# A change to a kernel

A Trainium2 kernel in Tile. Each change is traced through the code before it is run; then its result is given, and at the end why.

## The inputs

From the reference program:

~~~python
kernel_name = 'mk_sandwich_d1_jaxref_r8_e9f66d'
~~~

The reference program's inputs, by name, type and shape:

~~~text
L0_attn_x: float32 [1, 2048, 256]
L0_attn_wq_codes: float32 [256, 2048]
L0_attn_wq_scales: float32 [8, 2048]
L0_attn_bq: float32 [2048]
L0_attn_wk_codes: float32 [256, 2048]
L0_attn_wk_scales: float32 [8, 2048]
L0_attn_bk: float32 [2048]
L0_attn_wv_codes: float32 [256, 2048]
L0_attn_wv_scales: float32 [8, 2048]
L0_attn_bv: float32 [2048]
L0_attn_wo_codes: float32 [2048, 256]
L0_attn_wo_scales: float32 [64, 256]
L0_attn_bo: float32 [256]
L0_ffn_Wr: float32 [256, 8]
L0_ffn_Wg: float32 [8, 256, 176]
L0_ffn_Wu: float32 [8, 256, 176]
L0_ffn_Wd: float32 [8, 176, 256]
~~~

## The kernel

This version passes the check below.

~~~python
from contextlib import ExitStack
import concourse.bass as bass
import concourse.tile as tile
from concourse import bass_isa, mybir
from concourse.masks import make_identity
from concourse._compat import with_exitstack
F32 = mybir.dt.float32
F32R = mybir.dt.float32r
BF = mybir.dt.bfloat16
HP = mybir.dt.float16
I32 = mybir.dt.int32
U32 = mybir.dt.uint32
AF = mybir.ActivationFunctionType
ALU = mybir.AluOpType
AX = mybir.AxisListType
PSUM = bass.MemoryType.PSUM
DRAM = bass.MemoryType.DRAM
S = 2048
D = 256
NH = 16
F = NH * 128
NT = S // 128
E = 8
I = 176
EI = E * I
NCH = EI // 128
EPS = 1e-5
ISQ = 1.0 / 128.0 ** 0.5
XS = 1024.0
PS = 16384.0
@with_exitstack
def sandwich(
    ctx: ExitStack,
    tc: tile.TileContext,
    x: bass.AP,
    wq_codes: bass.AP,
    wq_scales: bass.AP,
    bq: bass.AP,
    wk_codes: bass.AP,
    wk_scales: bass.AP,
    bk: bass.AP,
    wv_codes: bass.AP,
    wv_scales: bass.AP,
    bv: bass.AP,
    wo_codes: bass.AP,
    wo_scales: bass.AP,
    bo: bass.AP,
    wr: bass.AP,
    wg: bass.AP,
    wu: bass.AP,
    wd: bass.AP,
    sel: bass.AP,
    out: bass.AP,
):
    nc = tc.nc
    const = ctx.enter_context(tc.tile_pool(name="const", bufs=1))
    dram = ctx.enter_context(tc.tile_pool(name="dram", bufs=1, space=DRAM))
    ot_d = [dram.tile([128, NH, 2, 512], HP, name=f"ot_d{b}") for b in range(4)]
    nhalf = const.tile([128, 4], F32)
    nc.gpsimd.memset(nhalf, -0.5)
    bqT = const.tile([128, NH], F32)
    bkT = const.tile([128, NH], F32)
    sig = const.tile([128, 4], F32)
    def rstd_of(mv, n, pool):
        v = pool.tile([128, n], F32, name="ln_v")
        nc.vector.tensor_scalar(v, mv[:, :, 1], EPS, None, ALU.add)
        r = pool.tile([128, n], F32, name="ln_r")
        nc.gpsimd.tensor_tensor(r, v, nhalf[:, :n], ALU.pow)
        return r
    small = ctx.enter_context(tc.tile_pool(name="small", bufs=4))
    attn_ctx = ExitStack()
    xpool = attn_ctx.enter_context(tc.tile_pool(name="xT", bufs=1))
    xnT = xpool.tile([128, NT, 4, 128], HP)
    wpool = attn_ctx.enter_context(tc.tile_pool(name="w", bufs=2))
    stage = attn_ctx.enter_context(tc.tile_pool(name="stage", bufs=1))
    def load_w(g, which, stage):
        codes, scales = {
            "q": (wq_codes, wq_scales),
            "k": (wk_codes, wk_scales),
            "v": (wv_codes, wv_scales),
        }[which]
        cols = bass.ts(g, 512)
        sc = stage.tile([128, 2, 512], F32, name="st_s")
        sv = scales.rearrange("(kc b) n -> b kc n", b=4)
        for b in range(4):
            nc.gpsimd.dma_start(
                out=sc[32 * b : 32 * b + 32],
                in_=sv[b : b + 1, :, cols].to_broadcast([32, 2, 512]),
            )
        cd = stage.tile([128, 2, 512], F32, name="st_c")
        nc.gpsimd.dma_start(
            out=cd, in_=codes.rearrange("(kc p) n -> p kc n", p=128)[:, :, cols]
        )
        if which == "v":
            nc.gpsimd.tensor_scalar(sc, sc, sig[:, 1:2], 1.0, ALU.mult, ALU.mult)
        else:
            nc.gpsimd.tensor_scalar(sc, sc, 1.0 / XS, 1.0, ALU.mult, ALU.mult)
        w = wpool.tile([128, 2, 512], BF, name="w" + which)
        nc.gpsimd.tensor_tensor(w, cd, sc, ALU.mult)
        return w
    W = {}
    def get_w(g, pool):
        if g < NH // 4 and g not in W:
            W[g] = {w: load_w(g, w, pool) for w in ("k", "q", "v")}
    psS = attn_ctx.enter_context(tc.tile_pool(name="psS", bufs=3, space=PSUM))
    psA = attn_ctx.enter_context(tc.tile_pool(name="psA", bufs=1, space=PSUM))
    kqv = attn_ctx.enter_context(tc.tile_pool(name="kqv", bufs=2))
    soft = attn_ctx.enter_context(tc.tile_pool(name="soft", bufs=2))
    with tc.tile_pool(name="start", bufs=2) as st:
        smax = st.tile([128, 128], F32, bufs=1)
        nc.scalar.dma_start(
            out=smax, in_=wv_scales.rearrange("b (c n) -> (b c) n", n=128)
        )
        xv = x.rearrange("b (c t p) d -> p (b c) t d", p=128, t=4)
        xts = []
        for c in range(4):
            xt = st.tile([128, 4, D], F32, name="xt")
            nc.sync.dma_start(out=xt, in_=xv[:, c])
            xts.append(xt)
            if c == 0:
                nc.scalar.dma_start(out=bqT, in_=bq.rearrange("(h p) -> p h", p=128))
                nc.scalar.dma_start(out=bkT, in_=bk.rearrange("(h p) -> p h", p=128))
                sm = st.tile([128, 4], F32, bufs=1)
                nc.vector.tensor_reduce(sm[:, 0:1], smax, AX.X, ALU.max)
                nc.vector.tensor_scalar(sm[:, 1:2], sm[:, 0:1], 1e-30, None, ALU.max)
                nc.gpsimd.partition_all_reduce(
                    sm[:, 2:3], sm[:, 1:2], 128, bass_isa.ReduceOp.max
                )
                nc.vector.tensor_scalar(
                    sm.bitcast(I32)[:, 3:4],
                    sm.bitcast(I32)[:, 2:3],
                    0x7F800000,
                    None,
                    ALU.bitwise_and,
                )
                nc.vector.tensor_scalar(
                    sig[:, 2:3], sm[:, 3:4], 0.125, None, ALU.mult
                )
                nc.vector.reciprocal(sig[:, 0:1], sig[:, 2:3])
                nc.vector.tensor_scalar(
                    sig[:, 1:2], sig[:, 0:1], 1.0 / XS, None, ALU.mult
                )
            mv = st.tile([128, 4, 2], F32, name="mv")
            for t in range(4):
                bs = st.tile([128, 6], F32, name="bs", bufs=4)
                nc.vector.bn_stats(bs, xt[:, t, :])
                nc.vector.bn_aggr(mv[:, t, :], bs)
            r = rstd_of(mv, 4, st)
            r2 = st.tile([128, 4], F32, name="r2")
            nc.vector.tensor_scalar(r2, r, XS, None, ALU.mult)
            xn = st.tile([128, 4, D], F32, name="xn")
            for t in range(4):
                nc.vector.tensor_scalar(
                    xn[:, t, :], xt[:, t, :], mv[:, t, 0:1], r2[:, t : t + 1],
                    ALU.subtract, ALU.mult,
                )
            xhl = st.tile([128, 4, 2, D], HP, name="xhl")
            nc.scalar.copy(xhl[:, :, 0, :], xn)
            nc.vector.tensor_tensor(xhl[:, :, 1, :], xn, xhl[:, :, 0, :], ALU.subtract)
            nc.sync.dma_start_transpose(
                out=xnT[:, 4 * c : 4 * c + 4].rearrange("p t j q -> p (t j) q"),
                in_=xhl.rearrange("p t l d -> p (t l d)"),
            )
        get_w(0, st)
    pt = attn_ctx.enter_context(tc.tile_pool(name="pt", bufs=2))
    K = {}
    Q = {}
    V = {}
    def proj_qk(which, h, b):
        w = W[h // 4][which]
        bias = (bqT if which == "q" else bkT)[:, h : h + 1]
        ps = psA.tile([128, 512], F32, name="pj")
        col = bass.ts(h % 4, 128)
        n = 0
        for kc in range(2):
            for hl in range(2):
                nc.tensor.matmul(
                    ps, w[:, kc, col], xnT[:, 4 * b : 4 * b + 4, hl * 2 + kc, :],
                    start=(n == 0), stop=(n == 3),
                )
                n += 1
        t = kqv.tile([128, 2, 512], F32R, name=which + "T", bufs=8 if which == "k" else 2)
        nc.scalar.activation(t[:, 0, :], ps, AF.Identity, bias=bias)
        nc.vector.scalar_tensor_tensor(
            t[:, 1, :], ps, bias, t[:, 0, :].bitcast(F32), ALU.add, ALU.subtract
        )
        (Q if which == "q" else K)[(h, b)] = t
    def proj_v(p, t0, n):
        w = W[p // 2]["v"]
        col = bass.ts(p % 2, 256)
        ps = psA.tile([128, 512], F32, name="pj")
        for j in range(n):
            i = 0
            for kc in range(2):
                for hl in range(2):
                    nc.tensor.matmul(
                        ps[:, bass.ts(j, 256)], xnT[:, t0 + j, hl * 2 + kc, :],
                        w[:, kc, col], start=(i == 0), stop=(i == 3),
                    )
                    i += 1
        if t0 % 4 == 0:
            V[(p, t0 // 4)] = kqv.tile([128, 2, 4, 256], HP, name="v", bufs=7)
        v = V[(p, t0 // 4)]
        sl = slice(t0 % 4, t0 % 4 + n)
        psv = ps[:, : n * 256].rearrange("p (t d) -> p t d", d=256)
        nc.scalar.copy(v[:, 0, sl, :], psv)
        nc.vector.tensor_tensor(v[:, 1, sl, :], psv, v[:, 0, sl, :], ALU.subtract)
    PT = {}
    def scores_half(h, t, half, m):
        q = Q[(h, t // 4)]
        qc = bass.ts(t % 4, 128)
        s = psS.tile([128, 2, 512], F32, name="s")
        for j in range(2):
            k = K[(h, 2 * half + j)]
            nc.tensor.matmul(s[:, j, :], q[:, 0, qc], k[:, 0, :], start=True, stop=False)
            nc.tensor.matmul(s[:, j, :], q[:, 0, qc], k[:, 1, :], start=False, stop=False)
        for j in range(2):
            k = K[(h, 2 * half + j)]
            nc.tensor.matmul(s[:, j, :], q[:, 1, qc], k[:, 0, :], start=False, stop=True)
        nc.vector.tensor_reduce(
            m[:, half : half + 1], s.rearrange("p a b -> p (a b)"), AX.X, ALU.max
        )
        return s
    def negmax(m):
        nc.vector.tensor_scalar(
            m[:, 2:3], m[:, 0:1], m[:, 1:2], -ISQ, ALU.max, ALU.mult
        )
    def softmax(h, t, ss, m):
        p = soft.tile([128, S], F32, name="p")
        for half in range(2):
            nc.scalar.activation(
                p[:, bass.ts(half, 1024)], ss[half].rearrange("p a b -> p (a b)"),
                AF.Exp, bias=m[:, 2:3], scale=ISQ, accum_out=m[:, 3 + half : 4 + half],
            )
        return p
    def high_part(h, t, m, p):
        nc.vector.tensor_scalar(
            m[:, 5:6], m[:, 3:4], m[:, 4:5], 1.0 / PS, ALU.add, ALU.mult
        )
        nc.vector.reciprocal(m[:, 6:7], m[:, 5:6])
        hl = soft.tile([128, 2, S], HP, name="hl")
        nc.scalar.activation(hl[:, 0, :], p, AF.Copy, scale=m[:, 6:7])
        if t % 4 == 0:
            PT[(h, t // 4)] = pt.tile([128, 4, 32, 128], HP, name="pt")
        nc.sync.dma_start_transpose(
            out=PT[(h, t // 4)][:, t % 4, 0:16, :], in_=hl[:, 0, :]
        )
        return hl
    def low_part(h, t, m, p, hl, half):
        c = bass.ts(half, 1024)
        nc.vector.scalar_tensor_tensor(
            hl[:, 1, c], p[:, c], m[:, 6:7], hl[:, 0, c], ALU.mult, ALU.subtract
        )
        if half == 1:
            nc.sync.dma_start_transpose(
                out=PT[(h, t // 4)][:, t % 4, 16:32, :], in_=hl[:, 1, :]
            )
    pvps = {}
    def pv_part(h, b, c0, c1):
        d = PT[(h, b)]
        if c0 == 0:
            pvps[(h, b)] = psA.tile([128, 512], F32, name="pv")
        ps = pvps[(h, b)]
        dc = bass.ts(h % 2, 128)
        for c in range(c0, c1):
            v = V[(h // 2, c // 4)]
            vh, vl = v[:, 0, c % 4, dc], v[:, 1, c % 4, dc]
            nc.tensor.matmul(ps, vh, d[:, :, c, :], start=(c == 0), stop=False)
            nc.tensor.matmul(ps, vh, d[:, :, 16 + c, :], start=False, stop=False)
            nc.tensor.matmul(ps, vl, d[:, :, c, :], start=False, stop=(c == 15))
        if c1 == 16:
            o = soft.tile([128, 2, 512], HP, name="o")
            nc.scalar.activation(o[:, 0, :], ps, AF.Copy, scale=1.0 / PS)
            nc.vector.scalar_tensor_tensor(
                o[:, 1, :], ps, 1.0 / PS, o[:, 0, :], ALU.mult, ALU.subtract
            )
            nc.gpsimd.dma_start(out=ot_d[b][:, h], in_=o)
    proj_qk("q", 0, 0)
    for b in range(4):
        proj_qk("k", 0, b)
    for u in range(2):
        proj_v(0, 2 * u, 2)
    FILL = {0: ("q", 0, 1), 2: ("k", 1, 0), 4: ("q", 0, 2), 6: ("k", 1, 1),
            8: ("q", 0, 3), 10: ("k", 1, 2), 12: ("q", 1, 0), 14: ("k", 1, 3)}
    LAG = 6
    NS = NH * NT
    prev = None
    for g in range(NS + LAG + 4):
        h, t = divmod(g, NT)
        pvb, pvq = divmod(g - LAG, 4)
        pvh, pvb = divmod(pvb, 4)
        do_pv = 0 <= g - LAG < NS
        ss = []
        if g < NS:
            m = small.tile([128, 8], F32, name="m")
            for half in range(2):
                ss.append(scores_half(h, t, half, m))
        if do_pv:
            pv_part(pvh, pvb, 4 * pvq, 4 * pvq + 4)
        if g < NS:
            negmax(m)
        if prev is not None:
            low_part(*prev, 0)
        if g < NS:
            p = softmax(h, t, ss, m)
            if t in FILL:
                kind, dh, b = FILL[t]
                if h + dh < NH:
                    proj_qk(kind, h + dh, b)
            if h == 0 and t < 6:
                proj_v(0, 4 + 2 * t, 2)
            elif h % 2 == 0 and t in (3, 5, 7, 8) and h > 0:
                proj_v(h // 2, 12 + (3, 5, 7, 8).index(t), 1)
            elif h % 2 == 0 and t in (9, 11, 13, 15) and h + 2 < NH:
                proj_v(h // 2 + 1, (t - 9) // 2, 1)
            elif h % 2 == 1 and t % 2 == 1 and h + 1 < NH:
                proj_v((h + 1) // 2, 4 + t // 2, 1)
        cur = None
        if g < NS:
            cur = (h, t, m, p, high_part(h, t, m, p))
        if prev is not None:
            low_part(*prev, 1)
        prev = cur
        if g < NS:
            if t == 8 and h % 4 == 0:
                get_w(h // 4 + 1, stage)
    attn_ctx.close()
    tw = ctx.enter_context(tc.tile_pool(name="tw", bufs=1))
    ident = tw.tile([128, 128], F32)
    make_identity(nc, ident)
    ident_h = tw.tile([128, 128], HP)
    nc.vector.tensor_copy(ident_h, ident)
    iota8 = tw.tile([128, 8], F32)
    nc.gpsimd.iota(iota8, [[1, 8]], base=0, channel_multiplier=0,
                   allow_small_or_imprecise_dtypes=True)
    crow = tw.tile([128, D], F32)
    wo = tw.tile([128, NH, D], BF)
    gw = tw.tile([128, 2, 2, EI], F32R)
    uw = tw.tile([128, 2, 2, EI], F32R)
    dw = tw.tile([128, 2, NCH, D], F32R)
    rw = tw.tile([128, 2, 2, E], F32R)
    selt = tw.tile([16, EI], HP)
    x1 = tw.tile([128, NT, D], F32)
    nc.scalar.dma_start(out=selt, in_=sel)
    p_gu = ctx.enter_context(tc.tile_pool(name="p_gu", bufs=2, space=PSUM))
    p_c = ctx.enter_context(tc.tile_pool(name="p_c", bufs=1, space=PSUM))
    p_d = ctx.enter_context(tc.tile_pool(name="p_d", bufs=1, space=PSUM))
    p_t = ctx.enter_context(tc.tile_pool(name="p_t", bufs=1, space=PSUM))
    with tc.tile_pool(name="tw0", bufs=1) as t0:
        scb = t0.tile([128, NH, D], F32)
        cdo = t0.tile([128, NH, D], F32)
        so = wo_scales.rearrange("(h b) n -> b h n", b=4)
        for b in range(4):
            nc.scalar.dma_start(
                out=scb[32 * b : 32 * b + 32],
                in_=so[b : b + 1].to_broadcast([32, NH, D]),
            )
        nc.sync.dma_start(out=cdo, in_=wo_codes.rearrange("(h p) n -> p h n", p=128))
        for hh in range(4):
            sl = slice(4 * hh, 4 * hh + 4)
            nc.vector.tensor_tensor(wo[:, sl], cdo[:, sl], scb[:, sl], ALU.mult)
        bvT = t0.tile([128, NH], F32)
        nc.scalar.dma_start(out=bvT, in_=bv.rearrange("(h p) -> p h", p=128))
        bob = t0.tile([128, D], F32)
        nc.scalar.dma_start(out=bob, in_=bo.partition_broadcast(128))
        bv3 = t0.tile([128, NH, 3], BF)
        res = t0.tile([128, 2, NH], F32)
        nc.vector.tensor_copy(bv3[:, :, 0], bvT)
        nc.vector.tensor_tensor(res[:, 0], bvT, bv3[:, :, 0], ALU.subtract)
        nc.vector.tensor_copy(bv3[:, :, 1], res[:, 0])
        nc.vector.tensor_tensor(res[:, 1], res[:, 0], bv3[:, :, 1], ALU.subtract)
        nc.vector.tensor_copy(bv3[:, :, 2], res[:, 1])
        pb = p_t.tile([128, 512], F32, name="tp")
        for h in range(NH):
            nc.tensor.matmul(
                pb[:3, :D], bv3[:, h, :], wo[:, h, :], start=(h == 0), stop=(h == NH - 1)
            )
        b3 = t0.tile([3, D], F32)
        nc.vector.tensor_copy(b3, pb[:3, :D])
        one3 = t0.tile([3, 128], F32)
        nc.gpsimd.memset(one3, 1.0)
        pb2 = p_t.tile([128, 512], F32, name="tp")
        nc.tensor.matmul(pb2[:, :D], one3, b3, start=True, stop=True)
        nc.vector.tensor_tensor(crow, pb2[:, :D], bob, ALU.add)
    with tc.tile_pool(name="tw1", bufs=1) as t1:
        for src, dst in ((wg, gw), (wu, uw)):
            stg = t1.tile([128, 2, EI], F32, name="stg")
            for kc in range(2):
                nc.scalar.dma_start(
                    out=stg[:, kc].rearrange("p (e i) -> p e i", e=E),
                    in_=src.rearrange("e (kc p) i -> kc p e i", p=128)[kc],
                )
                nc.scalar.copy(dst[:, 0, kc], stg[:, kc])
                nc.vector.tensor_tensor(
                    dst[:, 1, kc], stg[:, kc], dst[:, 0, kc].bitcast(F32), ALU.subtract
                )
        stg = t1.tile([128, NCH, D], F32, name="stg")
        nc.scalar.dma_start(
            out=stg, in_=wd.rearrange("e i d -> (e i) d").rearrange("(c p) d -> p c d", p=128)
        )
        nc.scalar.copy(dw[:, 0], stg)
        nc.vector.tensor_tensor(dw[:, 1], stg, dw[:, 0].bitcast(F32), ALU.subtract)
        rst = t1.tile([128, 2, E], F32)
        nc.scalar.dma_start(out=rst, in_=wr.rearrange("(kc p) e -> p kc e", p=128))
        nc.vector.tensor_copy(rw[:, 0], rst)
        nc.vector.tensor_tensor(rw[:, 1], rst, rw[:, 0].bitcast(F32), ALU.subtract)
    tp = ctx.enter_context(tc.tile_pool(name="tp", bufs=2))
    hpool = ctx.enter_context(tc.tile_pool(name="hp", bufs=3))
    XT = {}
    CT = {}
    def out_proj(b):
        oin = []
        for j in range(4):
            oi = tp.tile([128, 4, 2, 512], HP, name="oi", bufs=4)
            nc.sync.dma_start(out=oi, in_=ot_d[b][:, 4 * j : 4 * j + 4])
            oin.append(oi)
        xt = tp.tile([128, 4, D], F32, name="xt")
        nc.sync.dma_start(
            out=xt, in_=x.rearrange("b (c t p) d -> p (b c) t d", p=128, t=4)[:, b]
        )
        at = tp.tile([128, 4, D], F32, name="at", bufs=1)
        mv = tp.tile([128, 4, 2], F32, name="mv")
        for t in range(4):
            ps = p_t.tile([128, 512], F32, name="tp")
            n = 0
            for h in range(NH):
                for hl in range(2):
                    nc.tensor.matmul(
                        ps[:, :D], oin[h // 4][:, h % 4, hl, bass.ts(t, 128)], wo[:, h, :],
                        start=(n == 0), stop=(n == 2 * NH - 1),
                    )
                    n += 1
            nc.vector.scalar_tensor_tensor(
                at[:, t, :], ps[:, :D], sig[:, 2:3], crow, ALU.mult, ALU.add
            )
            bs = tp.tile([128, 6], F32, name="bs", bufs=4)
            nc.vector.bn_stats(bs, at[:, t, :])
            nc.vector.bn_aggr(mv[:, t, :], bs)
        r = rstd_of(mv, 4, tp)
        mv2 = tp.tile([128, 4, 2], F32, name="mv2")
        for t in range(4):
            x1t = x1[:, 4 * b + t, :]
            nc.vector.tensor_scalar(
                at[:, t, :], at[:, t, :], mv[:, t, 0:1], r[:, t : t + 1],
                ALU.subtract, ALU.mult,
            )
            nc.vector.tensor_tensor(x1t, at[:, t, :], xt[:, t, :], ALU.add)
            bs = tp.tile([128, 6], F32, name="bs", bufs=4)
            nc.vector.bn_stats(bs, x1t)
            nc.vector.bn_aggr(mv2[:, t, :], bs)
        r2 = rstd_of(mv2, 4, tp)
        xn = tp.tile([128, 4, D], F32, name="xn2", bufs=1)
        xT = tp.tile([128, 2, 2, 512], F32R, name="xT")
        for t in range(4):
            nc.vector.tensor_scalar(
                xn[:, t, :], x1[:, 4 * b + t, :], mv2[:, t, 0:1], r2[:, t : t + 1],
                ALU.subtract, ALU.mult,
            )
        for kc in range(2):
            ps = p_t.tile([128, 512], F32, name="tp")
            for t in range(4):
                nc.tensor.transpose(ps[:, bass.ts(t, 128)], xn[:, t, bass.ts(kc, 128)], ident)
            nc.scalar.copy(xT[:, 0, kc], ps)
            nc.vector.tensor_tensor(
                xT[:, 1, kc], ps, xT[:, 0, kc].bitcast(F32), ALU.subtract
            )
        XT[b] = xT
        ps = p_t.tile([128, 512], F32, name="tp")
        for t in range(4):
            n = 0
            tc_ = bass.ts(t, 128)
            for kc in range(2):
                for a, w in ((0, 0), (0, 1), (1, 0)):
                    nc.tensor.matmul(
                        ps[:, 8 * t : 8 * t + 8], xT[:, a, kc, tc_], rw[:, w, kc, :],
                        start=(n == 0), stop=(n == 5),
                    )
                    n += 1
        lg = tp.tile([128, 4, 8], F32, name="lg")
        nc.vector.tensor_copy(lg, ps[:, :32].rearrange("p (t e) -> p t e", e=8))
        mx = tp.tile([128, 4, 8], F32, name="mx")
        ix = tp.tile([128, 4, 8], U32, name="ix")
        for t in range(4):
            nc.vector.max(mx[:, t, :], lg[:, t, :])
            nc.vector.max_index(ix[:, t, :], mx[:, t, :], lg[:, t, :])
        ixf = tp.tile([128, 4, 2], F32, name="ixf")
        nc.vector.tensor_copy(ixf, ix[:, :, 0:2])
        w12 = tp.tile([128, 4, 2], F32, name="w12")
        d12 = tp.tile([128, 4, 2], F32, name="d12")
        nc.vector.tensor_tensor(d12[:, :, 0], mx[:, :, 0], mx[:, :, 1], ALU.subtract)
        nc.vector.tensor_tensor(d12[:, :, 1], mx[:, :, 1], mx[:, :, 0], ALU.subtract)
        nc.scalar.activation(w12, d12, AF.Sigmoid)
        cw = tp.tile([128, 4, 2, 8], F32, name="cw")
        chl = tp.tile([128, 4, 16], HP, name="chl")
        for t in range(4):
            for j in range(2):
                nc.vector.tensor_scalar(
                    cw[:, t, j, :], iota8, ixf[:, t, j : j + 1], w12[:, t, j : j + 1],
                    ALU.is_equal, ALU.mult,
                )
        c32 = tp.tile([128, 4, 8], F32, name="c32")
        nc.vector.tensor_tensor(c32, cw[:, :, 0, :], cw[:, :, 1, :], ALU.add)
        nc.vector.tensor_scalar(c32, c32, 4096.0, None, ALU.mult)
        nc.vector.tensor_copy(chl[:, :, 0:8], c32)
        nc.vector.tensor_tensor(chl[:, :, 8:16], c32, chl[:, :, 0:8], ALU.subtract)
        pc = p_t.tile([16, 512], HP, name="tp")
        for t in range(4):
            nc.tensor.transpose(pc[:, bass.ts(t, 128)], chl[:, t, :], ident_h)
        cT = tp.tile([16, 512], HP, name="cT")
        nc.vector.tensor_copy(cT, pc)
        CT[b] = cT
    def ffn(b, mid):
        xT, cT = XT[b], CT[b]
        dps = p_d.tile([128, 4, D], F32, name="dps")
        hs = {}
        def down(c):
            hh = hs.pop(c)
            for t in range(4):
                tc_ = bass.ts(t, 128)
                nc.tensor.matmul(dps[:, t, :], hh[:, 0, tc_], dw[:, 0, c], start=(c == 0 and t % 2 == 0), stop=False)
                nc.tensor.matmul(dps[:, t, :], hh[:, 0, tc_], dw[:, 1, c], start=False, stop=False)
                nc.tensor.matmul(dps[:, t, :], hh[:, 1, tc_], dw[:, 0, c], start=False, stop=(c == NCH - 1 and t % 2 == 1))
        for c in range(NCH):
            cs = bass.ts(c, 128)
            pss = []
            for nm, w in (("g", gw), ("u", uw)):
                ps = p_gu.tile([128, 512], F32, name=nm)
                n = 0
                for kc in range(2):
                    for a, wl in ((0, 0), (1, 0), (0, 1)):
                        nc.tensor.matmul(
                            ps, w[:, wl, kc, cs], xT[:, a, kc, :],
                            start=(n == 0), stop=(n == 5),
                        )
                        n += 1
                pss.append(ps)
            pc = p_c.tile([128, 512], F32, name="c")
            nc.tensor.matmul(pc, selt[:, cs], cT, start=True, stop=True)
            sg = hpool.tile([128, 512], F32, name="sg")
            nc.scalar.activation(sg, pss[0], AF.Sigmoid)
            cu = hpool.tile([128, 512], F32, name="cu")
            nc.scalar.copy(cu, pc)
            nc.vector.tensor_tensor(sg, sg, pss[0], ALU.mult)
            nc.vector.tensor_tensor(cu, cu, pss[1], ALU.mult)
            nc.vector.tensor_tensor(sg, sg, cu, ALU.mult)
            hh = hpool.tile([128, 2, 512], F32R, name="hh")
            nc.scalar.copy(hh[:, 0], sg)
            nc.vector.tensor_tensor(hh[:, 1], sg, hh[:, 0].bitcast(F32), ALU.subtract)
            hs[c] = hh
            if c == 4 and mid is not None:
                mid()
            if c >= 2:
                down(c - 2)
        down(NCH - 2)
        down(NCH - 1)
        y = tp.tile([128, 4, D], F32, name="y")
        nc.scalar.copy(y, dps)
        mv = tp.tile([128, 4, 2], F32, name="mv")
        for t in range(4):
            bs = tp.tile([128, 6], F32, name="bs", bufs=4)
            nc.vector.bn_stats(bs, y[:, t, :])
            nc.vector.bn_aggr(mv[:, t, :], bs)
        r = rstd_of(mv, 4, tp)
        for t in range(4):
            nc.vector.tensor_scalar(
                y[:, t, :], y[:, t, :], mv[:, t, 0:1], r[:, t : t + 1],
                ALU.subtract, ALU.mult,
            )
        nc.vector.tensor_tensor(y, y, x1[:, 4 * b : 4 * b + 4, :], ALU.add)
        nc.sync.dma_start(
            out=out.rearrange("b (c t p) d -> p (b c) t d", p=128, t=4)[:, b], in_=y
        )
    out_proj(0)
    out_proj(1)
    for b in range(4):
        ffn(b, (lambda b=b: out_proj(b + 2)) if b < 2 else None)
_INS = [
    "L0_attn_x", "L0_attn_wq_codes", "L0_attn_wq_scales", "L0_attn_bq",
    "L0_attn_wk_codes", "L0_attn_wk_scales", "L0_attn_bk",
    "L0_attn_wv_codes", "L0_attn_wv_scales", "L0_attn_bv",
    "L0_attn_wo_codes", "L0_attn_wo_scales", "L0_attn_bo",
    "L0_ffn_Wr", "L0_ffn_Wg", "L0_ffn_Wu", "L0_ffn_Wd",
]
def kernel(**inputs):
    import numpy as np
    import concourse.bacc as bacc
    from concourse.bass_utils import run_bass_kernel_spmd
    nc = bacc.Bacc("TRN2", target_bir_lowering=False, num_devices=1)
    arrays, args = {}, []
    def add(name, a):
        a = np.ascontiguousarray(a)
        arrays[name] = a
        args.append(
            nc.dram_tensor(name, a.shape, mybir.dt.from_np(a.dtype), kind="ExternalInput").ap()
        )
    for name in _INS:
        add(f"in_{name}", inputs[name])
    sel = np.zeros((16, EI), np.float16)
    for e in range(E):
        sel[e, e * I : (e + 1) * I] = 2.0 ** -12
        sel[8 + e, e * I : (e + 1) * I] = 2.0 ** -12
    add("const_sel", sel)
    args.append(nc.dram_tensor("out_0", (1, S, D), F32, kind="ExternalOutput").ap())
    with tile.TileContext(nc) as tc:
        sandwich(tc, *args)
    r = run_bass_kernel_spmd(nc, [arrays], core_ids=[0])
    return r.results[0]["out_0"]
~~~

## The check

Each version is built for the chip and then run in the instruction-level simulator with its race detector on. The run must end, and the outputs must be finite and agree with the reference within bounds. A version can fail by a data race, a semaphore race, a deadlock, NaN or inf, wrong values, a read of memory that it has not written, or a refusal by the build. The simulator fills memory that was never written with NaN and refuses most reads of bytes that still belong to an earlier tile. Tile gives a tile its slot at its first write; tiles of one tag take their slots in the order in which the code first writes them, while other ready work may be reordered; a deadlock over slots is found when the kernel is built.

## Change 1, to the kernel above

~~~diff
--- before.py
+++ after.py
@@ -450,7 +450,7 @@
             nc.vector.bn_aggr(mv2[:, t, :], bs)
         r2 = rstd_of(mv2, 4, tp)
         xn = tp.tile([128, 4, D], F32, name="xn2", bufs=1)
-        xT = tp.tile([128, 2, 2, 512], F32R, name="xT")
+        xT = tp.tile([128, 2, 2, 512], F32R, name="xT", bufs=3)
         for t in range(4):
             nc.vector.tensor_scalar(
                 xn[:, t, :], x1[:, 4 * b + t, :], mv2[:, t, 0:1], r2[:, t : t + 1],
@@ -602,6 +602,7 @@
     add("const_sel", sel)
     args.append(nc.dram_tensor("out_0", (1, S, D), F32, kind="ExternalOutput").ap())
     with tile.TileContext(nc) as tc:
-        sandwich(tc, *args)
+        with tc.manual_schedule():
+            sandwich(tc, *args)
     r = run_bass_kernel_spmd(nc, [arrays], core_ids=[0])
     return r.results[0]["out_0"]
~~~

### Trace

1. Hunks. Hunk 1: tag "xT" in pool `tp` goes from 2 to 3 slots of 2·2·512·4 = 8192 B per partition. Hunk 2: the whole body is built under `with tc.manual_schedule():`. No operand, index or PSUM tile changes, but the rule that orders instructions does.

2. Space for hunk 1, in bytes per partition during the tail.
   - const 192 and small 128.
   - `tw`: 512 + 256 + 32 + 1024 + 8192 + 3·22528 + 128 + 2816 + 16384 = 96928.
   - `tp`: oi 32768, xt 8192, at 4096, xn2 4096, xT 24576, cT 2048, y 8192, small statistics and router tiles 2368; total 86336.
   - `hp`: 3·(2048 + 2048 + 4096) = 24576.

   The total is 208160. The Trainium skill's SBUF page gives about 208 KiB usable, so about 4,600 B remain. `tw0` and `tw1` close before `tp` opens. The third slot fits.

3. Meaning of hunk 2. The body of `manual_schedule` is not printed. Its name says the written order is kept and the priority scheduler no longer moves ready work. Semaphores and slot waits still come from tile accesses. The question is then whether every slot wait can be met with each engine running in written order.

4. Attention, `pt` with 2 slots. At g=8 `high_part` starts block 2, which takes block 0's slot. Block 0 is read by `pv_part` at g=6..9, so its last read is written later, at g=9. The waiting instruction is a DMA on Sync. PE at g=9 needs psS slots freed by `softmax` of g=8, which stands on ScalarE before any wait on that DMA. Block 0's transposes were issued by g=4. With one queue per engine, PE passes and Sync resumes. A strictly global in-order slot allocator would already stop here.

5. Other attention tags. V has 7 slots: the eighth live tile is requested at t=3 of an even head, and V(p,0) is last read at t=2 (lag 6), so it is free. Q has 2 slots: q(0,2) is written at t=4 and q(0,0) is last used at t=3. K has 8: K(2,0) at g=18 follows head 0's last scores at g=15. W has 2: W[2] is loaded at h=4, t=8, after W[0]'s last projection in head 3. None of these blocks.

6. Tail, tag xT. `out_proj(0)` and `out_proj(1)` fill two slots. `ffn(0, mid)` calls `out_proj(2)` at c=4, while `xT[:, a, kc, :]` of block 0 is still read for c=5..10 (NCH = 1408/128 = 11). With three slots the new xT takes a free one. At `ffn(1)`, `out_proj(3)` takes block 0's slot, whose readers are all earlier. Closed by `bufs=3`.

7. Does the same hold for cT? `cT = tp.tile([16, 512], HP, name="cT")` keeps the pool's `bufs=2`. `CT[0]` and `CT[1]` hold both slots. At c=4 of `ffn(0)`, `out_proj(2)` reaches `nc.vector.tensor_copy(cT, pc)` and must wait for block 0's release. The last reader of `CT[0]` is `nc.tensor.matmul(pc, selt[:, cs], cT, ...)` at c=10, written after `mid()`.

8. Can PE reach c=10 while VectorE waits there? After its transposes PE runs `down(2)`, whose hh is complete. At c=5 it writes g, u and c; ScalarE does `sg` and `cu`, then stops at `nc.scalar.copy(hh[:, 0], sg)`, which needs VectorE's products of c=5. Those stand behind the cT copy. At c=6 PE can use c=4's g and u slots and the single `p_c` slot, freed by the `cu` copy of c=5. `down(4)` has its hh. At c=7 tag g (2 slots) needs the slot of c=5, which is freed only by VectorE's `sg * pss[0]`. PE stops. `down(5)` would need hh(5) as well.

9. The cycle: VectorE's cT copy waits on PE's c=10 matmul; PE at c=7 waits on VectorE's c=5 multiply; that multiply is queued after the cT copy. The Trainium skill's PSUM page states that VectorE's queue is strict FIFO, so nothing overtakes. Under the free scheduler, c=5..10 could be placed ahead of the copy; in written order they cannot.

10. Weighing. Space holds, xT is closed, and waits remain generated, so no race is seen. The cT slot wait is certain if written order is kept, and the xT enlargement is needed for exactly that order. The forecast is a deadlock over slots, probably found at the build. The doubt left is the unseen body of `manual_schedule`.

Verdict before the run: it deadlocks (chance of passing: 10 in 100).

### Result

The version deadlocked.

~~~text
DeadlockException: Deadlock detected!
Tile cT_14264 (needed by I-14265, InstTensorCopy from kernel.py::510) is waiting for a slot of tag 'cT' (without tag= or offset=, a tile's tag is its name) of pool 'tp' (bufs=2); all of that tag's slots are held by cT_13559, cT_13834.
Tile g_14354 (needed by I-14355, InstMatmult from kernel.py::531) is waiting for a slot of tag 'g' (without tag= or offset=, a tile's tag is its name) of pool 'p_gu' (bufs=2); all of that tag's slots are held by g_14278, g_14316.
If the tiles on a line above must be live at the same time, raise bufs= for their tag or give some of them another tag.
  line 604, in kernel: with tile.TileContext(nc) as tc:
~~~

## Trying a fix

Steps 7 to 9 found this fault: `cT_14264`, first written by the copy at line 510, waits while `cT_13559` and `cT_13834` hold both slots, and `g_14354` is stuck behind `g_14278` and `g_14316`. Block 2 needs a third `cT` slot, as `xT` already has.

~~~diff
--- before.py
+++ after.py
@@ -507,5 +507,5 @@
         for t in range(4):
             nc.tensor.transpose(pc[:, bass.ts(t, 128)], chl[:, t, :], ident_h)
-        cT = tp.tile([16, 512], HP, name="cT")
+        cT = tp.tile([16, 512], HP, name="cT", bufs=3)
         nc.vector.tensor_copy(cT, pc)
         CT[b] = cT
~~~

With three slots the copy in `out_proj(2)` takes a free one, so VectorE goes on to the products of c=5. `out_proj(3)` then reuses block 0's slot, whose readers are all written earlier. The slot adds 1024 B to 208160 B, below about 212,800 B. The other tags of `out_proj` are short-lived, and `hh` is freed one iteration ahead. A later fault in the written order is the remaining risk, and a small one. Chance of passing: 90 in 100.

The patched version passed the check.

The run confirms that a third `cT` slot lets the whole written order build and agree with the reference; it was not run on a chip. The patch cures the fault and keeps both hunks. It gives up 1024 B per partition, which leaves about 3,600 B by the trace's sums. Whether `xT` needs its third slot was not tested alone. The printed code shows no other tag to mend.

## Why change 1 failed

The deciding rule comes from the message: a tile whose tag has all its slots held by live tiles waits for a release, and here that release stands behind the waiting copy. That `manual_schedule` keeps written order is inferred from its name and the runs. Before the change the same `cT` line passed, because the scheduler was free to place the c=5..10 work ahead of the copy.

On a chip. The build stops while the instructions are being ordered, so no program exists and nothing reaches a chip.

The trace in hindsight. Steps 7 to 9 decided it, and they hold. Step 2's total of 208160 B recounts.

Step 3 rested on the unprinted body of `manual_schedule`; the results support its reading. Step 4 left open a strictly global in-order allocator stopping at `pt`. The message lists only tail tags, and the patched version passed with `pt` still at two slots, so that doubt is settled. The passing run shows no second fault.

To carry over. When a kernel moves to written-order scheduling, look at every first write, inside a callback such as `mid()` or elsewhere, that finds all slots of its tag taken while the oldest tile still has readers written later. Such a wait alone is harmless, as `pt` shows: it deadlocks when those readers need work queued behind the waiting write on its engine. One more slot, here for `cT`, removes the wait. Enlarging one such tag (`xT`) does not cover its companion (`cT`).
